# A change to a kernel

A Trainium2 kernel in Tile for eight cores. Each change is traced through the code before it is run; then its result is given, and at the end why.

## The inputs

From the reference program:

~~~python
kernel_name = 'mk_recurrent_d1_jaxref_r8_fd75f4'
~~~

The reference program's inputs, by name, type and shape, before any split over the cores:

~~~text
L0_attn_hidden: bfloat16 [2, 1024, 128]
L0_attn_norm1_w: bfloat16 [128]
L0_attn_norm2_w: bfloat16 [128]
L0_attn_g_wq: bfloat16 [128, 128]
L0_attn_g_kv_down: bfloat16 [128, 32]
L0_attn_g_k_up: bfloat16 [32, 32]
L0_attn_g_v_up: bfloat16 [32, 32]
L0_attn_g_wo: bfloat16 [128, 128]
L0_attn_l_wq: bfloat16 [128, 128]
L0_attn_l_wk: bfloat16 [128, 32]
L0_attn_l_wv: bfloat16 [128, 32]
L0_attn_l_wo: bfloat16 [128, 128]
L0_ffn_router_weight: bfloat16 [8, 128]
L0_ffn_router_bias: bfloat16 [8]
L0_ffn_gate_up_proj: bfloat16 [8, 512, 128]
L0_ffn_gate_up_proj_bias: bfloat16 [8, 512]
L0_ffn_down_proj: bfloat16 [8, 128, 256]
L0_ffn_down_proj_bias: bfloat16 [8, 128]
~~~

## The kernel

This version passes the check below.

~~~python
import numpy as np
import ml_dtypes
import concourse.bass as bass
from concourse import mybir
F32 = mybir.dt.float32
I32 = mybir.dt.int32
BF = mybir.dt.bfloat16
AF = mybir.ActivationFunctionType
ALU = mybir.AluOpType
AX = mybir.AxisListType
CORES = ("core_a", "core_b", "hbm")
G4 = ("core_b", "hbm")
GROUPS = [list(range(8))]
def input_shard_spec():
    return {
        "L0_attn_hidden": ("core_a", None, None),
        "L0_attn_g_wq": (None, G4),
        "L0_attn_g_k_up": (None, G4),
        "L0_attn_g_v_up": (None, G4),
        "L0_ffn_gate_up_proj": (CORES, None, None),
        "L0_ffn_gate_up_proj_bias": (CORES, None),
        "L0_ffn_down_proj": (CORES, None, None),
    }
def _rope_table(pos, base):
    inv = 1.0 / base ** (np.arange(0, 8, 2, dtype=np.float32) / np.float32(8))
    ang = pos[:, None].astype(np.float32) * inv[None, :].astype(np.float32)
    c, s = np.cos(ang), np.sin(ang)
    C = np.repeat(c, 2, axis=1)
    S = np.stack([-s, s], axis=-1).reshape(len(pos), 8)
    return np.stack([C, S], axis=1).astype(np.float32)
def _tables():
    g = _rope_table(np.arange(1024), 1000000.0).reshape(8, 128, 2, 8).transpose(1, 0, 2, 3)
    l = _rope_table(np.arange(288), 10000.0).reshape(3, 96, 2, 8).transpose(1, 0, 2, 3)
    cons = np.zeros((128, 176), np.float32)
    cons[:, :128] = g.reshape(128, 128)
    cons[:96, 128:] = l.reshape(96, 48)
    per = np.zeros((8, 128, 336), ml_dtypes.bfloat16)
    flags = np.zeros((8, 128, 8), np.float32)
    for c in range(8):
        b, j = divmod(c, 4)
        flags[c, :, 4 * b:4 * b + 4] = 1.0
        for kt, (q0, w) in enumerate(QW):
            kk = 96 * kt + np.arange(96)[:, None]
            qq = q0 + np.arange(w)[None, :]
            d = qq - kk
            m = (d >= 0) & (d < 32)
            if j == 0:
                m &= kk >= 32
            per[c, :96, QOFF[kt]:QOFF[kt] + w] = m
    per[:, :, 320:336] = flags.view(ml_dtypes.bfloat16)
    return cons, per
QW = ((32, 96), (96, 128), (192, 96))
QOFF = (0, 96, 224)
SCALE = float(1 / np.sqrt(8))
PMAX = float(7.0 * (1.0 + np.tanh(0.851 * 7.0)))
LATE = 5
def kernel(tc, ins, outs):
    nc = tc.nc
    cons_np, per_np = _tables()
    dr = dict(cons=nc.inline_tensor(cons_np, name="ropec"), per=nc.inline_tensor(per_np, name="percore"))
    with tc.sbuf_pool(name="sb", bufs=1) as sb, tc.sbuf_pool(name="wk", bufs=2) as wk, \
            tc.psum_pool(name="ps", bufs=1) as ps:
        aw = sb.tile([128, 8, 768], BF, name="aw")
        got = sb.tile([32, 8, 288], BF, name="got")
        ao = sb.tile([128, 2, 8, 128], BF, name="ao")
        with tc.manual_schedule():
            with tc.collective(replica_groups=GROUPS, shared_outs=[aw[:], got[:], ao[:, 0], ao[:, 1]], sems=4) as cc:
                _body(tc, nc, ins, outs[0], dr, sb, wk, ps, cc, aw, got, ao)
def _body(tc, nc, ins, out, dr, sb, wk, ps, cc, aw, got, ao):
    V, A, T, P = nc.vector, nc.scalar, nc.tensor, nc.gpsimd
    x = ins["L0_attn_hidden"][0]
    r_w, r_a, r_o0, r_o1 = cc.sems
    def S_(dt=F32, n=1024):
        return ps.tile([128, n], dt, name="s", tag="s", bufs=2)
    def F_(dt=F32, n=512):
        return ps.tile([128, n], dt, name="f", tag="f", bufs=3)
    def tl(shape, dt, name):
        return sb.tile(shape, dt, name=name)
    def fill(eng, ap, val):
        two = np.array([val, val], ml_dtypes.bfloat16).view(np.float32)[0]
        eng.memset(ap.bitcast(F32), float(two))
    xa = tl([128, 8, 128], BF, "xa")
    xr = x.rearrange("(t p) d -> p t d", p=128)
    n1 = tl([128, 1], BF, "n1")
    wg = tl([128, 64], BF, "wg")
    kvu = tl([32, 16], BF, "kvu")
    cons = tl([128, 176], F32, "cons")
    nc.sync.dma_start(out=xa[:, 0:4], in_=xr[:, 0:4])
    nc.scalar.dma_start(out=n1[:], in_=ins["L0_attn_norm1_w"][:].unsqueeze(1))
    nc.sync.dma_start(out=wg[:, 32:64], in_=ins["L0_attn_g_kv_down"][:, :])
    nc.scalar.dma_start(out=wg[:, 0:32], in_=ins["L0_attn_g_wq"][:, :])
    nc.sync.dma_start(out=kvu[:, 0:8], in_=ins["L0_attn_g_k_up"][:, :])
    nc.scalar.dma_start(out=kvu[:, 8:16], in_=ins["L0_attn_g_v_up"][:, :])
    nc.sync.dma_start(out=xa[:, 4:8], in_=xr[:, 4:8])
    nc.sync.dma_start(out=cons[:], in_=dr["cons"][:, :])
    tabg = cons[:, 0:128].rearrange("p (t c d) -> p t c d", t=8, c=2)
    tabl = cons[0:96, 128:176].rearrange("p (t c d) -> p t c d", t=3, c=2)
    we = tl([128, 4, 128], BF, "we")
    wd = tl([128, 256], BF, "wd")
    gub = tl([128, 4], BF, "gub")
    nc.sync.dma_start(out=we[:], in_=ins["L0_ffn_gate_up_proj"][0].rearrange("(c p) d -> p c d", p=128))
    nc.sync.dma_start(out=gub[:], in_=ins["L0_ffn_gate_up_proj_bias"][0].rearrange("(c p) -> p c", p=128))
    nc.sync.dma_start(out=wd[:], in_=ins["L0_ffn_down_proj"][0])
    pid = nc.sync.partition_id()
    j = pid % 4
    xf = tl([128, 2, 128], BF, "xf")
    nc.sync.dma_start(out=xf[:], in_=x[bass.ds(j * 256, 256), :].rearrange("(t p) d -> p t d", p=128))
    xh = tl([32, 128], BF, "xh")
    nc.sync.dma_start(out=xh[:], in_=x[bass.ds((j * 256 + 992) % 1024, 32), :])
    rw = tl([8, 128], BF, "rw")
    nc.sync.dma_start(out=rw[:], in_=ins["L0_ffn_router_weight"][:, :])
    rb = tl([1, 8], BF, "rb")
    nc.sync.dma_start(out=rb[:], in_=ins["L0_ffn_router_bias"][:].unsqueeze(0))
    db = tl([8, 128], BF, "db")
    nc.sync.dma_start(out=db[:], in_=ins["L0_ffn_down_proj_bias"][:, :])
    per = tl([128, 336], BF, "per")
    nc.sync.dma_start(out=per[:], in_=dr["per"][bass.ds(pid, 1)].rearrange("o p f -> p (o f)"))
    flg = per[0:32, 320:336].bitcast(F32)
    wo4 = tl([32, 4, 128], BF, "wo4")
    nc.sync.dma_start(out=wo4[:], in_=ins["L0_attn_g_wo"].rearrange("(g p) d -> p g d", p=32))
    n2 = tl([128, 1], BF, "n2")
    nc.sync.dma_start(out=n2[:], in_=ins["L0_attn_norm2_w"][:].unsqueeze(1))
    wl = tl([128, 192], BF, "wl")
    nc.sync.dma_start(out=wl[:, 0:128], in_=ins["L0_attn_l_wq"][:, :])
    nc.sync.dma_start(out=wl[:, 128:160], in_=ins["L0_attn_l_wk"][:, :])
    nc.sync.dma_start(out=wl[:, 160:192], in_=ins["L0_attn_l_wv"][:, :])
    wo2 = tl([128, 128], BF, "wo2")
    nc.sync.dma_start(out=wo2[:], in_=ins["L0_attn_l_wo"][:, :])
    onec = tl([128, 1], BF, "onec")
    V.memset(onec[:], 1.0)
    scr = tl([128, 2], F32, "scr")
    A.activation(scr[:, 0:1], onec[:], AF.Sqrt)
    wm = tl([128, 512], BF, "wm")
    fill(V, wm[:], 0.0)
    eye = tl([128, 128], BF, "eye")
    fill(P, eye[:], 0.0)
    P.affine_select(out=eye[:], in_=eye[:], compare_op=ALU.not_equal, fill=1.0, base=0,
                    pattern=[[-1, 128]], channel_multiplier=1)
    cen = tl([128, 128], BF, "cen")
    V.tensor_scalar(cen[:], eye[:], -1.0 / 128, None, op0=ALU.add)
    zq = tl([128, 8, 4, 32], BF, "zq")
    zk = tl([128, 8, 4, 32], BF, "zk")
    va = tl([128, 8, 16], BF, "va")
    fill(V, zq[:].rearrange("p t h d -> p (t h d)"), 0.0)
    fill(V, zk[:].rearrange("p t h d -> p (t h d)"), 0.0)
    fill(P, va[:].rearrange("p t d -> p (t d)"), 1.0)
    cm = tl([128, 128], BF, "cm")
    fill(P, cm[:], 0.0)
    P.affine_select(out=cm[:], in_=cm[:], compare_op=ALU.is_ge, fill=-30000.0, base=0,
                    pattern=[[1, 128]], channel_multiplier=-1)
    kz = tl([128, 4, 1024], BF, "kz")
    eyef = tl([128, 128], F32, "eyef")
    P.tensor_copy(eyef[:], eye[:])
    one = tl([1, 128], BF, "one")
    P.memset(one[:], 1.0)
    mine = tl([32, 8, 288], BF, "mine")
    P.memset(mine[:, :, 0:32], 0.0)
    w2 = tl([128, 352], BF, "w2")
    n2f = tl([128, 1], F32, "n2f")
    wo8 = tl([32, 8, 128], BF, "wo8")
    zl = tl([96, 3, 4, 4, 32], BF, "zl")
    zlk = tl([96, 3, 4, 32], BF, "zlk")
    vl = tl([96, 3, 4, 160], BF, "vl")
    ol = tl([96, 160], BF, "ol")
    vl40 = vl[:].rearrange("p t g (i s) -> p t g i s", s=40)
    ol40 = ol[:].rearrange("p (i s) -> p i s", s=40)
    fill(P, zl[:].rearrange("p t i g d -> p (t i g d)"), 0.0)
    fill(P, zlk[:].rearrange("p t g d -> p (t g d)"), 0.0)
    fill(P, ol[:], 0.0)
    P.memset(ol40[:, :, 0:8], 1.0)
    fill(P, vl[:].rearrange("p t g c -> p (t g c)"), 0.0)
    acc = ps.tile([128, 512], F32, name="acc")
    def warm(n, w=512):
        for _ in range(n):
            T.matmul(acc[:, 0:w], lhsT=wm[:, 0:128], rhs=wm[:, 0:w], start=True, stop=True)
    def newton(y, u, p, n):
        it = wk.tile([128, 64], I32, name="rs_i")[0:p, 0:n]
        t1 = wk.tile([128, 64], F32, name="rs_t")[0:p, 0:n]
        V.tensor_single_scalar(it, u.bitcast(I32), 1, op=ALU.arith_shift_right)
        yield
        V.tensor_scalar(it, it, -1.0, float(0x5F3759DF), op0=ALU.mult, op1=ALU.add)
        yield
        y0 = it.bitcast(F32)
        for k in range(2):
            V.tensor_tensor(t1, y0, y0, op=ALU.mult)
            yield
            V.scalar_tensor_tensor(t1, t1, -0.5, u, op0=ALU.mult, op1=ALU.mult)
            yield
            V.scalar_tensor_tensor(y, t1, 1.5, y0, op0=ALU.add, op1=ALU.mult)
            yield
            y0 = y
    warm(4)
    mn = tl([128, 128], BF, "mn")
    V.tensor_scalar(mn[:], cen[:], n1[:], None, op0=ALU.mult)
    pw = F_()
    T.matmul(pw[0:32, 64:192], lhsT=wg[:, 32:64], rhs=mn[:], start=True, stop=True)
    T.matmul(pw[:, 0:32], lhsT=mn[:], rhs=wg[:, 0:32], start=True, stop=True)
    kdT = tl([32, 128], BF, "kdT")
    A.copy(kdT[:], pw[0:32, 64:192])
    w1 = tl([128, 88], BF, "w1")
    xT = tl([128, 1024], BF, "xT")
    qT = tl([128, 1024], BF, "qT")
    kT = tl([128, 1024], BF, "kT")
    st = tl([128, 11, 6], F32, "st")
    mv = tl([128, 11, 2], F32, "mv")
    uu = tl([128, 8, 6], F32, "uu")
    t5 = tl([128, 8], F32, "t5")
    rr = tl([128, 8, 6], F32, "rr")
    uo = tl([128, 3], F32, "uo")
    ro = tl([128, 3], F32, "ro")
    nm = tl([128, 3], F32, "nm")
    P.memset(uo[:], 1.0)
    sq = tl([128, 8, 40], F32, "sq")
    ra = tl([128, 8, 40], F32, "ra")
    rb_ = tl([128, 8, 40], F32, "rb_")
    ms = tl([128, 8, 5], F32, "ms")
    H = (slice(0, 4), slice(4, 8))
    qk4 = lambda ap: ap.rearrange("p t (h d) -> p t h d", d=8)
    tb = lambda hf, c: tabg[:, H[hf], c].unsqueeze(2).to_broadcast([128, 4, 5, 8])
    def xt_front(hf):
        p = F_(BF, 1024)
        for t in range(4):
            T.transpose(p[:, t * 128:(t + 1) * 128], xa[:, 4 * hf + t], eye[:])
        return p
    def stats(hf):
        for t in range(4 * hf, 4 * hf + 4):
            V.bn_stats(st[:, t], xa[:, t])
        for t in range(4 * hf, 4 * hf + 4):
            V.bn_aggr(mv[:, t], st[:, t])
    ppv = [S_()[:, 0:512].rearrange("p (t c) -> p t c", t=4) for _ in range(2)]
    def proj(hf):
        for t in range(4):
            T.matmul(ppv[hf][:, t, 0:88], lhsT=xT[:, (4 * hf + t) * 128:(4 * hf + t + 1) * 128], rhs=w1[:],
                     start=True, stop=True)
        A.activation(sq[:, H[hf]], ppv[hf][:, :, 0:40], AF.Square)
    p0 = xt_front(0)
    A.copy(xT[:, 0:512], p0[:, 0:512])
    stats(0)
    T.matmul(pw[:, 32:48], lhsT=kdT[:], rhs=kvu[:], start=True, stop=True)
    sw_in = pw[:, 0:40].rearrange("p (c two) -> p c two", two=2)
    sw_out = w1[:, 40:80].rearrange("p (c two) -> p c two", two=2)
    V.tensor_copy(sw_out[:, :, 0], sw_in[:, :, 1])
    V.tensor_copy(sw_out[:, :, 1], sw_in[:, :, 0])
    V.tensor_copy(w1[:, 0:40], pw[:, 0:40])
    V.tensor_copy(w1[:, 80:88], pw[:, 40:48])
    proj(0)
    p1 = xt_front(1)
    A.copy(xT[:, 512:1024], p1[:, 0:512])
    stats(1)
    proj(1)
    wc = tl([128, 4, 128], BF, "wc")
    P.tensor_tensor(wc[:], we[:], we[:, :, 0:1].to_broadcast([128, 4, 128]), op=ALU.subtract)
    P.tensor_copy(wc[:, 0:2, 0:1], gub[:, 0:2].unsqueeze(2))
    P.tensor_scalar(wc[:, 2:4, 0:1], gub[:, 2:4].unsqueeze(2), 1.0, None, op0=ALU.add)
    fill(P, kz[:].rearrange("p h n -> p (h n)"), 0.0)
    mw = tl([128, 768], BF, "mw")
    pe = F_(BF, 1024)
    for c in range(2):
        T.transpose(pe[:, 512 + c * 128:512 + (c + 1) * 128], wd[:, c * 128:(c + 1) * 128], eye[:])
    for c in range(4):
        T.transpose(pe[:, c * 128:(c + 1) * 128], wc[:, c], eye[:])
    V.tensor_reduce(ms[:, H[0]], qk4(sq[:, H[0]]), axis=AX.X, op=ALU.add)
    V.tensor_tensor(qk4(ra[:, H[0]]), qk4(ppv[0][:, :, 0:40]), tb(0, 0), op=ALU.mult)
    V.tensor_scalar(uu[:, :, 5], mv[:, 0:8, 1], 1.0 + 1e-6, 1e-11, op0=ALU.mult, op1=ALU.add)
    V.tensor_reduce(ms[:, H[1]], qk4(sq[:, H[1]]), axis=AX.X, op=ALU.add)
    V.tensor_scalar(t5[:], uu[:, :, 5], 1e-6, None, op0=ALU.mult)
    V.tensor_tensor(qk4(rb_[:, H[0]]), qk4(ppv[0][:, :, 40:80]), tb(0, 1), op=ALU.mult)
    V.scalar_tensor_tensor(uu[:, :, 0:5], ms[:], 0.125, t5[:].unsqueeze(2).to_broadcast([128, 8, 5]),
                           op0=ALU.mult, op1=ALU.add)
    P.tensor_tensor(ra[:, H[0]], ra[:, H[0]], rb_[:, H[0]], op=ALU.add)
    A.activation(rr[:], uu[:], AF.Sqrt)
    A.activation(scr[:, 1:2], onec[:], AF.Exp)
    A.copy(mw[:], pe[:, 0:768])
    inc_w = cc.remote_dma_broadcast_einops(aw[:], mw[:], remote_sem=r_w, repeat="R p f -> S p R f")
    V.tensor_tensor(qk4(ra[:, H[1]]), qk4(ppv[1][:, :, 0:40]), tb(1, 0), op=ALU.mult)
    rf = rr[:].rearrange("p t c -> p (t c)")
    V.reciprocal(rf, rf)
    def norm_k(hf):
        V.tensor_tensor(zk[:, H[hf], :, 0:8], ra[:, H[hf], 32:40].unsqueeze(2).to_broadcast([128, 4, 4, 8]),
                        rr[:, H[hf], 4:5].unsqueeze(3).to_broadcast([128, 4, 4, 8]), op=ALU.mult)
    def norm_q(hf, eng=V):
        eng.tensor_tensor(zq[:, H[hf], :, 0:8], qk4(ra[:, H[hf]])[:, :, 0:4],
                          rr[:, H[hf], 0:4].unsqueeze(3).to_broadcast([128, 4, 4, 8]), op=ALU.mult)
    def norm_v(hf):
        V.tensor_tensor(va[:, H[hf], 0:8], ppv[hf][:, :, 80:88],
                        rr[:, H[hf], 5:6].to_broadcast([128, 4, 8]), op=ALU.mult)
    def turn(hf, z):
        pk = F_(BF, 1024)
        for t in range(4):
            T.transpose(pk[:, t * 128:(t + 1) * 128], z[:, 4 * hf + t].rearrange("p h d -> p (h d)"), eye[:])
        return pk
    norm_k(0)
    pk = turn(0, zk)
    norm_q(0)
    pq = turn(0, zq)
    A.copy(kT[:, 0:512], pk[:, 0:512])
    norm_v(0)
    for t in range(2):
        V.bn_stats(st[:, 8 + t], xf[:, t])
    V.bn_stats(st[0:32, 10], xh[:])
    V.tensor_copy(qT[:, 0:512], pq[:, 0:512])
    V.tensor_tensor(qk4(rb_[:, H[1]]), qk4(ppv[1][:, :, 40:80]), tb(1, 1), op=ALU.mult)
    norm_v(1)
    V.tensor_tensor(ra[:, H[1]], ra[:, H[1]], rb_[:, H[1]], op=ALU.add)
    norm_k(1)
    norm_q(1)
    xn = tl([128, 3, 128], F32, "xn")
    for t in range(2):
        V.bn_aggr(mv[:, 8 + t], st[:, 8 + t])
    V.bn_aggr(mv[0:32, 10], st[0:32, 10])
    V.tensor_scalar(uo[:, 0:2], mv[:, 8:10, 1], 1e-5, None, op0=ALU.add)
    V.tensor_scalar(uo[0:32, 2:3], mv[0:32, 10:11, 1], 1e-5, None, op0=ALU.add)
    for _ in newton(ro[:], uo[:], 128, 3):
        pass
    for t in range(2):
        V.tensor_scalar(xn[:, t], xf[:, t], mv[:, 8 + t, 0:1], ro[:, t:t + 1],
                        op0=ALU.subtract, op1=ALU.mult)
    V.tensor_scalar(xn[0:32, 2], xh[:], mv[0:32, 10, 0:1], ro[0:32, 2:3], op0=ALU.subtract, op1=ALU.mult)
    def prep1():
        pk, pq = turn(1, zk), turn(1, zq)
        yield
        V.tensor_copy(kT[:, 512:1024], pk[:, 0:512])
        V.tensor_copy(qT[:, 512:1024], pq[:, 0:512])
        for h in range(4):
            nc.sync.dma_start(out=kz[32 * h:32 * h + 32, h], in_=kT[32 * h:32 * h + 32, :])
        yield
    xnT = tl([128, 288], BF, "xnT")
    xnF = tl([128, 256], BF, "xnF")
    xnTf = tl([128, 288], F32, "xnTf")
    rwT = tl([128, 8], F32, "rwT")
    top = tl([128, 2, 8], F32, "top")
    cw = tl([128, 2, 8], F32, "cw")
    ew = tl([128, 2, 8], F32, "ew")
    nmx = tl([128, 2], F32, "nmx")
    ssum = tl([128, 2], F32, "ssum")
    cwh = tl([128, 2, 8], F32, "cwh")
    cwb = tl([128, 2, 8], BF, "cwb")
    cT = tl([8, 256], BF, "cT")
    y = tl([128, 2, 128], F32, "y")
    hT = tl([128, 8, 2, 256], BF, "hT")
    gg = tl([128, 2, 128], F32, "gg")
    def own():
        prw = F_(BF, 1024)
        T.transpose(prw[:, 0:8], rw[:], eye[0:8, 0:8])
        pxn = F_()
        T.transpose(pxn[:, 0:32], xn[0:32, 2], eyef[0:32, 0:32])
        for t in range(2):
            T.transpose(pxn[:, 32 + t * 128:160 + t * 128], xn[:, t], eyef[:])
        yield
        V.tensor_copy(rwT[:], prw[:, 0:8])
        V.tensor_copy(xnTf[:], pxn[:, 0:288])
        V.tensor_copy(xnF[:], xnTf[:, 32:288])
        P.memset(xnF[0:1, :], 1.0)
        P.tensor_copy(xnT[:], xnTf[:])
        yield
        plg = F_()
        for t in range(2):
            T.matmul(plg[:, t * 8:t * 8 + 8], lhsT=xnTf[:, 32 + t * 128:160 + t * 128], rhs=rwT[:],
                     start=True, stop=False)
            T.matmul(plg[:, t * 8:t * 8 + 8], lhsT=one[0:1, :], rhs=rb[:], start=False, stop=True)
        for t in range(2):
            V.max(top[:, t], plg[:, t * 8:t * 8 + 8])
        P.tensor_scalar(nmx[:], top[:, :, 0], -1.0, None, op0=ALU.mult)
        yield
        for t in range(2):
            A.activation(ew[:, t], plg[:, t * 8:t * 8 + 8], AF.Exp, bias=nmx[:, t:t + 1])
        yield
        for t in range(2):
            V.scalar_tensor_tensor(cw[:, t], plg[:, t * 8:t * 8 + 8], top[:, t, 3:4], ew[:, t],
                                   op0=ALU.is_ge, op1=ALU.mult)
        V.tensor_reduce(ssum[:], cw[:], axis=AX.X, op=ALU.add)
        V.reciprocal(ssum[:], ssum[:])
        V.tensor_tensor(cwb[:], cw[:], ssum[:].unsqueeze(2).to_broadcast([128, 2, 8]), op=ALU.mult)
        V.tensor_scalar(ssum[:], ssum[:], 0.5, None, op0=ALU.mult)
        V.tensor_tensor(cwh[:], cw[:], ssum[:].unsqueeze(2).to_broadcast([128, 2, 8]), op=ALU.mult)
        yield
        pct = F_(BF, 1024)
        for t in range(2):
            T.transpose(pct[0:8, t * 128:(t + 1) * 128], cwb[:, t], eye[:])
        V.tensor_copy(cT[:], pct[0:8, 0:256])
        yield
        py = F_()
        for t in range(2):
            T.matmul(py[:, t * 128:(t + 1) * 128], lhsT=cT[:, t * 128:(t + 1) * 128], rhs=db[:],
                     start=True, stop=True)
        V.tensor_copy(y[:], py[:, 0:256].rearrange("p (t d) -> p t d", t=2))
        yield
    def ffn():
        cc.wait_inc(r_w, inc_w, acquire=[aw[:]])
        pg, pu, po, th, uc, wide = {}, {}, {}, {}, {}, {}
        def st_a(e, dst, o):
            if e < LATE or e == 7:
                dst[e] = F_()
            else:
                if o == 256:
                    wide[e] = S_()
                dst[e] = wide[e][:, 2 * o:2 * o + 512]
            for c in range(2):
                T.matmul(dst[e][:, c * 256:(c + 1) * 256], lhsT=aw[:, e, o + c * 128:o + (c + 1) * 128],
                         rhs=xnF[:], start=True, stop=True)
        def st_b(e):
            th[e] = wk.tile([128, 512], BF, name="th")
            A.activation(th[e][:], pg[e][:], AF.Tanh, scale=0.851)
            uc[e] = wk.tile([128, 512], BF, name="uc")
            if e < LATE:
                V.tensor_scalar(uc[e][:], pu[e][:], 8.0, -6.0, op0=ALU.min, op1=ALU.max)
            else:
                A.copy(uc[e][:], pu[e][:])
                V.tensor_scalar(uc[e][:], uc[e][:], 8.0, -6.0, op0=ALU.min, op1=ALU.max)
        def st_c(e):
            g = wk.tile([128, 512], BF, name="gm")
            V.scalar_tensor_tensor(g[:], th[e][:], 1.0, pg[e][:], op0=ALU.add, op1=ALU.mult)
            V.tensor_scalar(g[:], g[:], PMAX, None, op0=ALU.min)
            (P if e < LATE else V).tensor_tensor(hT[:, e].rearrange("p c n -> p (c n)"), g[:], uc[e][:], op=ALU.mult)
        def st_d(e):
            po[e] = F_()
            for t in range(2):
                for c in range(2):
                    T.matmul(po[e][:, t * 128:(t + 1) * 128], lhsT=hT[:, e, c, t * 128:(t + 1) * 128],
                             rhs=aw[:, e, 512 + c * 128:512 + (c + 1) * 128], start=(c == 0), stop=(c == 1))
        def st_e(e):
            if e < LATE - 2:
                for t in range(2):
                    V.scalar_tensor_tensor(y[:, t], po[e][:, t * 128:(t + 1) * 128], cwh[:, t, e:e + 1], y[:, t],
                                           op0=ALU.mult, op1=ALU.add)
                return
            yt = wk.tile([128, 2, 128], F32, name="yt")
            for t in range(2):
                A.activation(yt[:, t], po[e][:, t * 128:(t + 1) * 128], AF.Copy, scale=cwh[:, t, e:e + 1])
            P.tensor_tensor(y[:], y[:], yt[:], op=ALU.add)
        for e in range(LATE):
            st_a(e, pu, 256)
            if e > 1:
                st_e(e - 2)
            yield
            st_a(e, pg, 0)
            yield
            st_b(e)
            if e > 0:
                st_d(e - 1)
            yield
            st_c(e)
            yield
        yield "late"
        for e in (LATE, LATE + 1):
            st_a(e, pu, 256)
            st_a(e, pg, 0)
        for k in range(LATE, 10):
            if k < 8:
                st_b(k)
            st_e(k - 2)
            if k < 8:
                st_c(k)
            if k == LATE + 1:
                st_a(7, pu, 256)
                st_a(7, pg, 0)
            if k < 9:
                st_d(k - 1)
            yield
        thy = tl([128, 2, 128], F32, "thy")
        A.activation(thy[:], y[:], AF.Tanh, scale=0.5)
        V.scalar_tensor_tensor(gg[:], thy[:], 1.0, y[:], op0=ALU.add, op1=ALU.mult)
        P.tensor_scalar(gg[:], gg[:], 0.5, None, op0=ALU.mult)
    def local_weights():
        P.tensor_copy(n2f[:], n2[:])
        P.tensor_scalar(w2[:, 0:160], wl[:, 0:160], n2f[:], None, op0=ALU.mult)
        P.tensor_scalar(w2[:, 320:352], wl[:, 160:192], n2f[:], None, op0=ALU.mult)
        w2i = w2[:, 0:160].rearrange("p (c two) -> p c two", two=2)
        w2s = w2[:, 160:320].rearrange("p (c two) -> p c two", two=2)
        yield
        P.tensor_copy(w2s[:, :, 0], w2i[:, :, 1])
        P.tensor_copy(w2s[:, :, 1], w2i[:, :, 0])
        yield
        for b in range(2):
            P.tensor_tensor(wo8[:, 4 * b:4 * b + 4], wo4[:],
                            flg[:, 4 * b:4 * b + 4].unsqueeze(2).to_broadcast([32, 4, 128]), op=ALU.mult)
            yield
    accv = acc[:, 0:288].rearrange("p (q h c) -> p q h c", q=8, h=4)
    att = tl([128, 8, 4, 8], BF, "att")
    rden = tl([128, 8, 4], F32, "rden")
    def score(qc, kb, hp):
        off = max(0, kb * 128 - qc * 512)
        w = 512 - off
        qs = qc * 512 + off
        sc = S_()
        scv = sc[:].rearrange("p (h c) -> p h c", h=2)
        diag = kb >= 4 * qc
        for i in range(2):
            h = 2 * hp + i
            rows = slice(32 * h, 32 * h + 32) if qc == 0 else slice(0, 128)
            kk = kT if qc == 0 else kz[:, h]
            T.matmul(scv[:, i, 0:w], lhsT=kk[rows, kb * 128:(kb + 1) * 128], rhs=qT[rows, qs:qs + w],
                     start=True, stop=not diag)
        if diag:
            for i in range(2):
                T.matmul(scv[:, i, 0:128], lhsT=eye[:], rhs=cm[:], start=False, stop=True)
        pt = wk.tile([128, 2, 512], BF, name="pt", bufs=5)
        A.activation(pt[:, :, 0:w], scv[:, :, 0:w], AF.Exp, scale=SCALE)
        return off, w, pt
    def close(jj):
        qs = slice(2 * jj, 2 * jj + 2)
        V.reciprocal(rden[:, qs], accv[:, qs, :, 8])
        V.tensor_tensor(att[:, qs], accv[:, qs, :, 0:8], rden[:, qs].unsqueeze(3).to_broadcast([128, 2, 4, 8]),
                        op=ALU.mult)
        yield
        pt = F_(BF, 1024)
        for t in range(2):
            T.transpose(pt[0:32, t * 128:(t + 1) * 128], att[:, 2 * jj + t].rearrange("p h d -> p (h d)"), eye[:])
        yield
        V.tensor_copy(mine[:, jj, 32:288], pt[0:32, 0:256])
        if jj < 3:
            V.tensor_copy(mine[:, jj + 1, 0:32], pt[0:32, 224:256])
        P.tensor_copy(mine[:, 4 + jj, 32:288], mine[:, jj, 32:288])
        if jj < 3:
            P.tensor_copy(mine[:, jj + 5, 0:32], mine[:, jj + 1, 0:32])
        yield
    g_p1, g_own, g_ffn, g_lw = prep1(), own(), ffn(), local_weights()
    steps = [(qc, kb, hp) for qc in range(2) for kb in range(4 * qc + 4) for hp in range(2)]
    plan = {0: [g_p1], 1: [g_p1], 2: [], 3: [g_own], 4: [g_own], 5: [g_own, g_lw]}
    for si in range(6, 24):
        plan[si] = [g_own, g_ffn, g_lw] if si < 10 else [g_own, g_ffn]
    done = {}
    nxt = 0
    late = False
    for si, (qc, kb, hp) in enumerate(steps):
        while nxt < len(steps) and nxt <= si + 2:
            done[nxt] = score(*steps[nxt])
            nxt += 1
        off, w, pt = done.pop(si)
        for i in range(2):
            h = 2 * hp + i
            for q in reversed(range(off // 128, 4)):
                qt = 4 * qc + q
                T.matmul(accv[:, qt, h], lhsT=pt[:, i, q * 128 - off:(q + 1) * 128 - off], rhs=va[:, kb, 0:9],
                         start=(si == 0 and i == 0 and q == 3), stop=(kb == qt), skip_group_check=True)
        for g in plan[si]:
            if g is g_ffn:
                if not late:
                    late = next(g) == "late"
            else:
                next(g, None)
        if hp == 1 and kb >= 4 * qc and kb % 2 == 1:
            g = close(kb // 2)
            for d in range(1, 4):
                plan.setdefault(si + d, []).insert(0, g)
    for si in range(24, 27):
        for g in plan.get(si, []):
            next(g, None)
    inc_a = cc.remote_dma_broadcast_einops(got[:], mine[:], remote_sem=r_a, rearrange="R p S f -> S p R f")
    for _ in g_lw:
        pass
    while not late:
        late = next(g_ffn) == "late"
    next(g_ffn)
    px = F_()
    T.matmul(px[:, 0:288], lhsT=eye[:], rhs=xnT[:], start=True, stop=False)
    cc.wait_inc(r_a, inc_a, acquire=[got[:]])
    for r in range(8):
        T.matmul(px[:, 0:288], lhsT=wo8[:, r], rhs=got[:, r], start=False, stop=(r == 7))
    x1T = tl([128, 288], BF, "x1T")
    V.tensor_copy(x1T[:], px[:, 0:288])
    x1q = tl([128, 288], BF, "x1q")
    V.tensor_tensor(x1q[:], x1T[:], x1T[:], op=ALU.mult)
    next(g_ffn)
    pa, pb = S_(), S_()
    pl = [pa[0:96, 0:512], pa[0:96, 512:1024], pb[0:96, 0:512]]
    for t in range(3):
        T.matmul(pl[t][:, 0:352], lhsT=x1T[:, t * 96:(t + 1) * 96], rhs=w2[:], start=True, stop=True)
    for t in range(3):
        T.matmul(pl[t][:, 352:353], lhsT=x1q[:, t * 96:(t + 1) * 96], rhs=onec[:], start=True, stop=True)
    sql = tl([96, 3, 160], F32, "sql")
    rl = tl([96, 3, 160], F32, "rl")
    rl2 = tl([96, 3, 160], F32, "rl2")
    ul = tl([96, 3, 21], F32, "ul")
    rrl = tl([96, 3, 21], F32, "rrl")
    msl = tl([96, 3, 20], F32, "msl")
    tl1 = tl([96, 3, 1], F32, "tl1")
    pv2 = pa[0:96].rearrange("p (t c) -> p t c", t=2)
    parts = ((slice(0, 2), pv2), (slice(2, 3), pb[0:96, 0:512].unsqueeze(1)))
    h8 = lambda ap: ap.rearrange("p t (h d) -> p t h d", d=8)
    for ts, pv in parts:
        A.activation(sql[:, ts], pv[:, :, 0:160], AF.Square)
    rope = []
    for ts, pv in parts:
        nt = ts.stop - ts.start
        tb = lambda c, ts=ts, nt=nt: tabl[:, ts, c].unsqueeze(2).to_broadcast([96, nt, 20, 8])
        rope.append(lambda ts=ts, pv=pv, tb=tb: V.tensor_tensor(h8(rl[:, ts]), h8(pv[:, :, 0:160]), tb(0), op=ALU.mult))
        rope.append(lambda ts=ts, pv=pv, tb=tb: V.tensor_tensor(h8(rl2[:, ts]), h8(pv[:, :, 160:320]), tb(1), op=ALU.mult))
    rope.append(lambda: V.tensor_tensor(rl[:], rl[:], rl2[:], op=ALU.add))
    for ts, pv in parts:
        V.tensor_scalar(ul[:, ts, 20:21], pv[:, :, 352:353], 1.0 / 128, 1e-6, op0=ALU.mult, op1=ALU.add)
    rope[0]()
    V.tensor_scalar(tl1[:], ul[:, :, 20:21], 1e-6, None, op0=ALU.mult)
    V.tensor_reduce(msl[:], h8(sql[:]), axis=AX.X, op=ALU.add)
    next(g_ffn)
    V.scalar_tensor_tensor(ul[:, :, 0:20], msl[:], 0.125, tl1[:].to_broadcast([96, 3, 20]),
                           op0=ALU.mult, op1=ALU.add)
    fill_in = rope[1:]
    for _ in newton(rrl[:].rearrange("p t c -> p (t c)"), ul[:].rearrange("p t c -> p (t c)"), 96, 63):
        if fill_in:
            fill_in.pop(0)()
    next(g_ffn)
    V.tensor_tensor(zlk[:, :, :, 0:8], rl[:, :, 128:160].rearrange("p t (g d) -> p t g d", g=4),
                    rrl[:, :, 16:20].unsqueeze(3).to_broadcast([96, 3, 4, 8]), op=ALU.mult)
    pk = F_(BF, 1024)
    for t in range(3):
        T.transpose(pk[:, t * 96:(t + 1) * 96], zlk[:, t].rearrange("p g d -> p (g d)"), eye[0:96, 0:96])
    klT = tl([128, 288], BF, "klT")
    A.copy(klT[:], pk[:, 0:288])
    for t in range(3):
        V.tensor_tensor(zl[:, t, :, :, 0:8].rearrange("p i g d -> p g i d"),
                        rl[:, t, 0:128].rearrange("p (g i d) -> p g i d", g=4, i=4),
                        rrl[:, t, 0:16].rearrange("p (g i) -> p g i", g=4).unsqueeze(3)
                        .to_broadcast([96, 4, 4, 8]), op=ALU.mult)
    pq = [F_(BF, 1024), F_(BF, 1024)]
    qlT = tl([128, 4, 288], BF, "qlT")
    for t in range(3):
        for i in range(4):
            o = (i % 2) * 288 + t * 96
            T.transpose(pq[i // 2][:, o:o + 96], zl[:, t, i].rearrange("p g d -> p (g d)"), eye[0:96, 0:96])
    vln = tl([96, 3, 32], BF, "vln")
    A.copy(qlT[:, 2:4].rearrange("p i n -> p (i n)"), pq[1][:, 0:576])
    V.tensor_copy(qlT[:, 0:2].rearrange("p i n -> p (i n)"), pq[0][:, 0:576])
    for t in range(3):
        V.tensor_scalar(vln[:, t], pl[t][:, 320:352], rrl[:, t, 20:21], None, op0=ALU.mult)
    P.tensor_copy(vl40[:, :, :, :, 0:8],
                  vln[:].rearrange("p t (g d) -> p t g d", g=4).unsqueeze(3).to_broadcast([96, 3, 4, 4, 8]))
    num, den = acc, F_()
    lsteps = [(kt, gh) for kt in range(3) for gh in range(2)]
    def lscore(kt, gh):
        q0, w = QW[kt]
        sc = S_()
        scv = sc[0:96].rearrange("p (g i c) -> p g i c", g=2, i=4)
        for i in range(4):
            for g2 in range(2):
                g = gh * 2 + g2
                T.matmul(scv[:, g2, i, 0:w], lhsT=klT[32 * g:32 * g + 32, kt * 96:(kt + 1) * 96],
                         rhs=qlT[32 * g:32 * g + 32, i, q0:q0 + w], start=True, stop=True)
        pt = wk.tile([96, 2, 4, 128], BF, name="ptl", bufs=5)
        A.activation(pt[:, :, :, 0:w], scv[:, :, :, 0:w], AF.Exp, scale=SCALE)
        mb = per[0:96, QOFF[kt]:QOFF[kt] + w].unsqueeze(1).unsqueeze(1).to_broadcast([96, 2, 4, w])
        V.tensor_tensor(pt[:, :, :, 0:w], pt[:, :, :, 0:w], mb, op=ALU.mult)
        return pt
    rdl = tl([128, 256], F32, "rdl")
    o2 = tl([128, 256], BF, "o2")
    fin = tl([128, 2, 128], F32, "fin")
    mo = tl([128, 2, 128], BF, "mo")
    incs = [None, None]
    def pv(kt, both):
        q0, w = QW[kt]
        for i in range(4):
            first = kt == 0 and i == 0
            last = kt == 2 and i == 3
            for dst, wt in ((num, lambda g: vl[:, kt, g, 32 * i:32 * i + 32]), (den, lambda g: ol[:, 32 * i:32 * i + 32])):
                for g in range(4):
                    T.matmul(dst[32 * g:32 * g + 32, q0 - 32:q0 - 32 + w], lhsT=wt(g),
                             rhs=both[g // 2][:, g % 2, i, 0:w], start=first, stop=last, skip_group_check=True)
    def divide(lo, hi):
        V.reciprocal(rdl[:, lo:hi], den[:, lo:hi])
        V.tensor_tensor(o2[:, lo:hi], num[:, lo:hi], rdl[:, lo:hi], op=ALU.mult)
    def finish(t, sem):
        pf = F_()
        T.matmul(pf[:, 0:128], lhsT=x1T[:, 32 + t * 128:160 + t * 128], rhs=eye[:], start=True, stop=False)
        T.matmul(pf[:, 0:128], lhsT=o2[:, t * 128:(t + 1) * 128], rhs=wo2[:], start=False, stop=True)
        V.tensor_tensor(fin[:, t], pf[:, 0:128], gg[:, t], op=ALU.mult)
        V.tensor_tensor(mo[:, t], fin[:, t], xf[:, t], op=ALU.add)
        incs[t] = cc.remote_dma_broadcast_einops(ao[:, t], mo[:, t], remote_sem=sem, repeat="R p f -> S p R f")
    a0, a1 = lscore(0, 0), lscore(0, 1)
    b0, b1 = lscore(1, 0), lscore(1, 1)
    for _ in g_ffn:
        pass
    pv(0, (a0, a1))
    c0, c1 = lscore(2, 0), lscore(2, 1)
    pv(1, (b0, b1))
    divide(0, 128)
    finish(0, r_o0)
    pv(2, (c0, c1))
    divide(128, 256)
    finish(1, r_o1)
    for t, sem in ((0, r_o0), (1, r_o1)):
        cc.wait_inc(sem, incs[t], acquire=[ao[:, t]])
        for b in range(2):
            (nc.sync if b == 0 else nc.scalar).dma_start(
                out=out[b].rearrange("(j t p) d -> p t j d", j=4, t=2)[:, t], in_=ao[:, t, 4 * b:4 * b + 4])
~~~

## The check

Each version is built for the chip and then run in the instruction-level simulator with its race detector on. The run must end, and the outputs must be finite and agree with the reference within bounds. A version can fail by a data race, a semaphore race, a deadlock, NaN or inf, wrong values, a read of memory that it has not written, or a refusal by the build. The simulator fills memory that was never written with NaN and refuses most reads of bytes that still belong to an earlier tile. Tile gives a tile its slot at its first write; tiles of one tag take their slots in the order in which the code first writes them, while other ready work may be reordered; a deadlock over slots is found when the kernel is built.

## Change 1, to the kernel above

~~~diff
--- before.py
+++ after.py
@@ -54,6 +54,8 @@
 SCALE = float(1 / np.sqrt(8))
 PMAX = float(7.0 * (1.0 + np.tanh(0.851 * 7.0)))
 LATE = 5
+BOUND_G = 16.0
+BOUND_L = 16.0
 def kernel(tc, ins, outs):
     nc = tc.nc
     cons_np, per_np = _tables()
@@ -275,6 +277,17 @@
     V.tensor_tensor(qk4(ra[:, H[1]]), qk4(ppv[1][:, :, 0:40]), tb(1, 0), op=ALU.mult)
     rf = rr[:].rearrange("p t c -> p (t c)")
     V.reciprocal(rf, rf)
+    okg = tl([128, 8, 5], F32, "okg")
+    okb = tl([128, 40], BF, "okb")
+    flag = tl([1, 2], F32, "flag")
+    flagi = tl([1, 2], I32, "flagi")
+    P.tensor_tensor(okg[:], rr[:, :, 0:5], rr[:, :, 0:5], op=ALU.mult)
+    P.tensor_tensor(okg[:], okg[:], ms[:], op=ALU.mult)
+    def count(ok, p, n, k):
+        pc = F_()
+        T.matmul(pc[0:1, 0:n], lhsT=onec[0:p], rhs=ok, start=True, stop=True)
+        V.tensor_reduce(flag[:, k:k + 1], pc[0:1, 0:n], axis=AX.X, op=ALU.add)
+        V.tensor_copy(flagi[:, k:k + 1], flag[:, k:k + 1])
     def norm_k(hf):
         V.tensor_tensor(zk[:, H[hf], :, 0:8], ra[:, H[hf], 32:40].unsqueeze(2).to_broadcast([128, 4, 4, 8]),
                         rr[:, H[hf], 4:5].unsqueeze(3).to_broadcast([128, 4, 4, 8]), op=ALU.mult)
@@ -360,6 +373,7 @@
             T.matmul(plg[:, t * 8:t * 8 + 8], lhsT=one[0:1, :], rhs=rb[:], start=False, stop=True)
         for t in range(2):
             V.max(top[:, t], plg[:, t * 8:t * 8 + 8])
+        V.tensor_single_scalar(okb[:], okg[:].rearrange("p t c -> p (t c)"), BOUND_G, op=ALU.is_le)
         P.tensor_scalar(nmx[:], top[:, :, 0], -1.0, None, op0=ALU.mult)
         yield
         for t in range(2):
@@ -384,6 +398,7 @@
             T.matmul(py[:, t * 128:(t + 1) * 128], lhsT=cT[:, t * 128:(t + 1) * 128], rhs=db[:],
                      start=True, stop=True)
         V.tensor_copy(y[:], py[:, 0:256].rearrange("p (t d) -> p t d", t=2))
+        count(okb[:], 128, 40, 0)
         yield
     def ffn():
         cc.wait_inc(r_w, inc_w, acquire=[aw[:]])
@@ -497,13 +512,13 @@
         pt = wk.tile([128, 2, 512], BF, name="pt", bufs=5)
         A.activation(pt[:, :, 0:w], scv[:, :, 0:w], AF.Exp, scale=SCALE)
         return off, w, pt
-    def close(jj):
+    def close(jj, pt=None):
         qs = slice(2 * jj, 2 * jj + 2)
         V.reciprocal(rden[:, qs], accv[:, qs, :, 8])
         V.tensor_tensor(att[:, qs], accv[:, qs, :, 0:8], rden[:, qs].unsqueeze(3).to_broadcast([128, 2, 4, 8]),
                         op=ALU.mult)
         yield
-        pt = F_(BF, 1024)
+        pt = pt or F_(BF, 1024)
         for t in range(2):
             T.transpose(pt[0:32, t * 128:(t + 1) * 128], att[:, 2 * jj + t].rearrange("p h d -> p (h d)"), eye[:])
         yield
@@ -546,6 +561,9 @@
     for si in range(24, 27):
         for g in plan.get(si, []):
             next(g, None)
+    fg = nc.values_load(flagi[0:1, 0:1], min_val=0, max_val=128 * 40)
+    with tc.If(fg < 128 * 40):
+        _safe_global(V, A, T, S_, F_, tl, wk, acc, accv, qT, kT, va, cm, eye, close)
     inc_a = cc.remote_dma_broadcast_einops(got[:], mine[:], remote_sem=r_a, rearrange="R p S f -> S p R f")
     for _ in g_lw:
         pass
@@ -682,3 +700,33 @@
         for b in range(2):
             (nc.sync if b == 0 else nc.scalar).dma_start(
                 out=out[b].rearrange("(j t p) d -> p t j d", j=4, t=2)[:, t], in_=ao[:, t, 4 * b:4 * b + 4])
+def _safe_global(V, A, T, S_, F_, tl, wk, acc, accv, qT, kT, va, cm, eye, close):
+    mx = tl([128, 1], F32, "sg_mx")
+    first = True
+    for t in range(8):
+        nk = (t + 1) * 128
+        for h in range(4):
+            rows = slice(32 * h, 32 * h + 32)
+            sc = S_()
+            for c in range(0, nk, 512):
+                w = min(512, nk - c)
+                last = c + w == nk
+                T.matmul(sc[:, c:c + w], lhsT=qT[rows, t * 128:(t + 1) * 128], rhs=kT[rows, c:c + w],
+                         start=True, stop=not last)
+            T.matmul(sc[:, nk - 128:nk], lhsT=cm[:], rhs=eye[:], start=False, stop=True)
+            V.reduce_max(mx[:], sc[:, 0:nk], axis=AX.X)
+            V.tensor_scalar(mx[:], mx[:], -SCALE, None, op0=ALU.mult)
+            pr = wk.tile([128, 1024], BF, name="sg_p", bufs=1)
+            A.activation(pr[:, 0:nk], sc[:, 0:nk], AF.Exp, bias=mx[:], scale=SCALE)
+            pT = S_(BF, 2048)
+            for kb in range(t + 1):
+                T.transpose(pT[:, kb * 128:(kb + 1) * 128], pr[:, kb * 128:(kb + 1) * 128], eye[:])
+            ps = wk.tile([128, 1024], BF, name="sg_t", bufs=1)
+            V.tensor_copy(ps[:, 0:nk], pT[:, 0:nk])
+            for kb in range(t + 1):
+                T.matmul(accv[:, t, h], lhsT=ps[:, kb * 128:(kb + 1) * 128], rhs=va[:, kb, 0:9],
+                         start=first, stop=(kb == t), skip_group_check=True)
+                first = False
+    for jj in range(4):
+        for _ in close(jj, S_(BF, 2048)):
+            pass
~~~

### Trace

1. The hunks, in order.
- Constants `BOUND_G` and `BOUND_L` are added.
- After `V.reciprocal(rf, rf)` come the SBUF tiles `okg`, `okb`, `flag` and `flagi`, two P multiplies, and a helper `count` that takes one tag-"f" PSUM tile.
- `own` gains one V compare into `okb`, and later `count(okb[:], 128, 40, 0)`.
- `close` gains an optional tile `pt`.
- After the `range(24, 27)` loop come `values_load` and a `tc.If` around `_safe_global`.
- `_safe_global` uses tag "s" tiles, `acc`, `att`, `mine`, `sg_mx`, `sg_p` and `sg_t`.

2. The new P operands. `rr[:, :, 0:5]` and `ms` are both [128, 8, 5] F32 in SBUF, starting at partition 0. `rr` is written by A (`AF.Sqrt`) and then by V (`reciprocal`). `ms` is written whole by the two `tensor_reduce` calls over `H[0]` and `H[1]`. All of these precede the P reads in the code. GpSimd may not touch PSUM, and nothing here is in PSUM. The second multiply reads `okg` just written on the same partitions, so each Q7 core reads only its own 16. Nothing later writes `rr` or `ms`. The first write precedes the first read in every case.

3. What value does `okg` take? `uu[:, :, 0:5] = 0.125*ms + t5`, with `t5` positive, and `rr = 1/sqrt(uu)`. So `okg = ms/(0.125*ms + t5)`, which is below 8 apart from rounding and the Sqrt table's error. Against `BOUND_G = 16.0`, every one of the 128 × 40 entries compares true, unless a NaN is present, and the passing code already feeds this `rr` onward. `okb` is therefore all 1.0, exact in bf16.

4. Is `count` legal? `onec[0:128]` is [128, 1] bf16 as lhsT and `okb` is [128, 40] bf16 as rhs, so the output is [1, 40] at `pc[0:1, 0:40]`, one bank, with `start=True, stop=True`. Each column sums to 128. V reduces 40 columns from PSUM into `flag[:, 0:1]`, F32 in SBUF, giving 5120. `tensor_copy` converts this to I32 in `flagi[:, 0:1]`. 5120 is exact in fp32. Column 1 of `flag` and `flagi` is never written; the only load is `flagi[0:1, 0:1]`, so nothing reads it.

5. Does the extra "f" tile starve? `own` is advanced at si = 3, 4, 5, 6, 7, 8, 9, and its seventh segment, at si = 9, holds `py` and then `pc`. The `close(1)` generator made at si = 7 sits at the front of plans 8, 9 and 10, so at si = 9 it takes an "f" tile that is held until si = 10. `ffn` starts at si = 6: `pu[0]` at 6, `pg[0]` at 7, `st_b(0)` at 8 (the last read of `pu[0]`), `st_c(0)` at 9 after `own`. `pct` ends at si = 8.
So at the moment of `pc` the three slots hold `pg[0]`, the close tile and `py`. The last read of `py` is `V.tensor_copy(y[:], ...)`, placed before `count`. T waits for that copy, which waits only for matmuls already issued. `pc` then takes the slot of `py`. V's reduce waits on T's count matmul; T waits on nothing later in V's queue. No cycle closes.

6. After `pc`: at si = 10, `pu[1]` needs a slot. `pg[0]` ended in `st_c(0)`, `pc` ended with the reduce, and the close tile ended with its copy. There is room. The other call of `close`, `close(kb // 2)`, still reaches `F_(BF, 1024)` because `pt` is None.

7. Which tiles are live at the If? `ffn` receives 18 advances, si = 6 to 23. Each `e` has four yields, so 16 cover e = 0 to 3, and two more leave `pu[4]` and `pg[4]` live. That is two of the three "f" slots. `wide[5]` and `wide[6]` come only after "late", so no "s" tile is held, since each score tile's last read is its Exp. Inside the branch, `close(jj, S_(BF, 2048))` takes "s" slots and leaves "f" alone. At any point the branch needs `sc` and `pT`, two slots of 4 KiB; the next `sc` needs an earlier one released, and its readers come before. `sg_p` and `sg_t` with `bufs=1` are likewise read out before their rewrite. No slot deadlock follows.

8. Do the operands inside the branch build?
- First trip: t = 0, nk = 128; c = 0, w = 128, `last` true, so `stop=False`, and the mask matmul on `sc[:, 0:128]` closes the group.
- Middle trip: t = 4, nk = 640; c = 0 fills one bank and stops, c = 512 fills 128 columns of the second bank, and the mask goes to 512:640.
- Last trip: t = 7, nk = 1024, mask 896:1024.

No matmul crosses a bank. `cm` holds −30000 where key > query with keys on partitions, so `cm.T @ eye` gives queries on partitions, as `sc` has them. The transposes are bf16 into a bf16 tile, even counts, 2 KiB in all. `bias=mx[:]` is [128, 1] F32 in SBUF. Row groups start at 0, 32, 64 and 96.

9. Is the accumulation in the branch sound? `start=first` is true only for t = 0, h = 0, kb = 0. By the Trainium skill's PSUM page, that clears the bits of the whole bank, so each later column group overwrites on its first matmul and adds afterwards. All readers of the old `accv` are closes that come earlier in the code. The branch would be a sound redo if taken.

10. Is the branch taken? `fg` is 5120 by steps 3 and 4, and `fg < 128 * 40` is false on every core, so the branch is skipped. `max_val=128 * 40` admits 5120. The load is ordered after V's copy to `flagi`, an access that Tile tracks. Results stay those of the passing code.

11. Could the If break the collective? `inc_w` was issued before it and `r_w` is awaited at si = 6; `inc_a` is issued after the branch. No remote write or wait lies inside, so cores cannot disagree on counts. `mine` is read by the broadcast after the If; its writers, in the branch or before it, are tracked accesses. How `tc.If` and `values_load` behave inside `manual_schedule` is not on the printed lines.

12. Two small checks. `pt or F_(...)` needs a tile to count as true; the tile class is not printed. SBUF grows by about 4.3 KiB per partition (`sg_p` and `sg_t` 2 KiB each, the rest small), and the large tiles (`aw` 12 KiB, `kz` and `hT` 8 KiB each) stand far below 208 KiB.

13. Weighing. No certain fault was found. The riskiest new access is `pc`, taken when all three "f" slots are in use; it is closed by `V.tensor_copy(y[:], ...)`, which frees the slot of `py` beforehand. The remaining doubt is the builder's handling of the conditional with `pu[4]` and `pg[4]` live across it. The forecast is that the version passes with the branch untaken.

Verdict before the run: it passes the check (chance of passing: 76 in 100).

### Result

The version passed the check.

## Why change 1 passed

A near version deadlocked:

~~~text
concourse.bass_interp.DeadlockException: Deadlock detected!
Tile f_864 (needed by I-855, BassTileConditionalBlock from kernel.py::565) is waiting for a slot of tag 'f' (without tag= or offset=, a tile's tag is its name) of pool 'ps' (bufs=3); only 2 of that tag's slots are held (by f_824, f_831), but this control-flow block can't start until as many are free as its body uses.
If the tiles on a line above must be live at the same time, raise bufs= for their tag or give some of them another tag.
Core 0, ins I-1515, InstRemoteDMABroadcastHostgenTriggerAnt from kernel.py::567 deadlocked waiting for instruction I-1498, InstTensorCopy from kernel.py::530 to complete in instruction I-1515
[cut]
~~~

From that version to this one:

~~~diff
--- before.py
+++ after.py
@@ -513,5 +513,5 @@
         A.activation(pt[:, :, 0:w], scv[:, :, 0:w], AF.Exp, scale=SCALE)
         return off, w, pt
-    def close(jj):
+    def close(jj, pt=None):
         qs = slice(2 * jj, 2 * jj + 2)
         V.reciprocal(rden[:, qs], accv[:, qs, :, 8])
@@ -519,5 +519,5 @@
                         op=ALU.mult)
         yield
-        pt = F_(BF, 1024)
+        pt = pt or F_(BF, 1024)
         for t in range(2):
             T.transpose(pt[0:32, t * 128:(t + 1) * 128], att[:, 2 * jj + t].rearrange("p h d -> p (h d)"), eye[:])
@@ -719,5 +719,5 @@
             pr = wk.tile([128, 1024], BF, name="sg_p", bufs=1)
             A.activation(pr[:, 0:nk], sc[:, 0:nk], AF.Exp, bias=mx[:], scale=SCALE)
-            pT = F_(BF, 1024)
+            pT = S_(BF, 2048)
             for kb in range(t + 1):
                 T.transpose(pT[:, kb * 128:(kb + 1) * 128], pr[:, kb * 128:(kb + 1) * 128], eye[:])
@@ -729,4 +729,4 @@
                 first = False
     for jj in range(4):
-        for _ in close(jj):
+        for _ in close(jj, S_(BF, 2048)):
             pass
~~~

The place most easily broken is the new `tc.If`. When it is reached, `ffn` has been advanced 18 times (si = 6 to 23), so `pu[4]` and `pg[4]` are live. Their last readers, `st_b(4)` and `st_c(4)`, are issued after the block. Two of the three "f" slots are therefore held and one is free.

The rule comes from the message: a control-flow block "can't start until as many are free as its body uses". In the near version the body took "f" tiles through `pT = F_(BF, 1024)` and through `close(jj)`, by the block's count more than the one slot left. The block waited for `f_864` while `f_824` and `f_831`, likely those two `ffn` tiles, stayed held. The broadcast then waited for `I-1498`, the tensor copy at line 530, which by the hunk headers is `P.tensor_copy(mine[:, jj + 5, 0:32], mine[:, jj + 1, 0:32])` in `close`.

Here `pT = S_(BF, 2048)` and `close(jj, S_(BF, 2048))` put every PSUM tile that the body takes on tag "s", and `pt or F_(BF, 1024)` keeps "f" only for the calls outside. Both "s" slots can be free at the If: every score tile ends with its Exp, `wide` is filled only after "late", and `pa, pb` come later.

The sum in `flagi` should be 128 × 40 = 5120, so the arm is likely untaken; its arithmetic is not shown by this run.

On a chip. No chip run of this version is shown, and a pass in the simulator leaves that open.

The trace in hindsight. The forecast was right. Step 7 decided it: two "f" slots live across the If, none of "s", and a body that leaves "f" alone. Of the branch's own tiles it tested only whether they rotate; it did not state that the block needs its slots free before it starts, which is what the message adds. Step 13 therefore ranked `pc` as the riskiest access, although the If block is the place where the near version broke. The pass settles the builder doubts of steps 11, 12 and 13: the conditional inside `manual_schedule` builds with `pu[4]` and `pg[4]` live, and `pt or F_(...)` works. It also settles the question of step 8 whether the operands inside the branch build; the arithmetic of steps 8 and 9 remains not run if the flag read 5120.

To carry over. When a Tile conditional is added in the middle of a pipeline, count for each tag the tiles still live across it that the body does not use and whose last readers come later; where there are any, compare the slots they leave with the number of tiles of that tag that the body uses, since by the message the block cannot start before as many are free.
